# A change to a kernel

A Trainium2 kernel in raw Bass. Each change is traced through the code before it is run; then its result is given, and at the end why.

## The inputs

The reference program's inputs, by name, type and shape:

~~~text
x: float32 [8, 112, 256]
ctx_512: float32 [8, 375, 128]
L0_attn_Wih_q: float32 [1024, 256]
L0_attn_Whh_q: float32 [1024, 256]
L0_attn_b_q: float32 [1024]
L0_attn_Wih_k: float32 [1024, 256]
L0_attn_Whh_k: float32 [1024, 256]
L0_attn_b_k: float32 [1024]
L0_attn_Wq1: float32 [64, 256]
L0_attn_bq1: float32 [64]
L0_attn_Wq2: float32 [1024, 64]
L0_attn_bq2: float32 [1024]
L0_attn_Wk1: float32 [64, 256]
L0_attn_bk1: float32 [64]
L0_attn_Wk2: float32 [256, 64]
L0_attn_bk2: float32 [256]
L0_attn_Wv: float32 [256, 256]
L0_attn_bv: float32 [256]
L0_attn_Wo: float32 [256, 1024]
L0_xattn_Wq: float32 [256, 256]
L0_xattn_bq: float32 [256]
L0_xattn_Wk: float32 [128, 256]
L0_xattn_bk: float32 [256]
L0_xattn_Wv: float32 [128, 256]
L0_xattn_bv: float32 [256]
L0_ffn_w_gate: int32 [768, 256]
L0_ffn_w_up: int32 [768, 256]
L0_ffn_w_down: int32 [256, 768]
L1_attn_Wq: float32 [256, 256]
L1_attn_bq: float32 [256]
L1_attn_Wk: float32 [256, 256]
L1_attn_bk: float32 [256]
L1_attn_Wv: float32 [256, 256]
L1_attn_bv: float32 [256]
L1_attn_Wo: float32 [256, 256]
L1_attn_bo: float32 [256]
L1_xattn_Wq: float32 [256, 256]
L1_xattn_bq: float32 [256]
L1_xattn_Wk: float32 [128, 256]
L1_xattn_bk: float32 [256]
L1_xattn_Wv: float32 [128, 256]
L1_xattn_bv: float32 [256]
L1_xattn_Wo: float32 [256, 256]
L1_xattn_bo: float32 [256]
L1_ffn_gate_w: float32 [9, 256]
L1_ffn_dyn_gate_w: float32 [8, 128, 256]
L1_ffn_dyn_up_w: float32 [8, 128, 256]
L1_ffn_dyn_down_w: float32 [8, 256, 128]
L1_ffn_sh_gate_w: float32 [1, 512, 256]
L1_ffn_sh_up_w: float32 [1, 512, 256]
L1_ffn_sh_down_w: float32 [1, 256, 512]
L2_attn_Wq: float32 [256, 1024]
L2_attn_Wk: float32 [256, 512]
L2_attn_Wv: float32 [256, 512]
L2_attn_Wo: float32 [1024, 256]
L2_xattn_ln1_g: float32 [256]
L2_xattn_ln1_b: float32 [256]
L2_xattn_ln2_g: float32 [256]
L2_xattn_ln2_b: float32 [256]
L2_xattn_a1_wq: float32 [16, 256, 32]
L2_xattn_a1_wk: float32 [16, 256, 32]
L2_xattn_a1_wv: float32 [16, 256, 32]
L2_xattn_a1_li1_w: float32 [512, 256]
L2_xattn_a1_li1_b: float32 [256]
L2_xattn_a1_lnx_g: float32 [256]
L2_xattn_a1_lnx_b: float32 [256]
L2_xattn_a1_lny_g: float32 [256]
L2_xattn_a1_lny_b: float32 [256]
L2_xattn_a1_ln3_g: float32 [256]
L2_xattn_a1_ln3_b: float32 [256]
L2_xattn_a1_li2_w: float32 [256, 1024]
L2_xattn_a1_li2_b: float32 [1024]
L2_xattn_a1_li3_w: float32 [1024, 256]
L2_xattn_a1_li3_b: float32 [256]
L2_xattn_a2_wq: float32 [16, 256, 32]
L2_xattn_a2_wk: float32 [16, 128, 32]
L2_xattn_a2_wv: float32 [16, 128, 32]
L2_xattn_a2_li1_w: float32 [512, 256]
L2_xattn_a2_li1_b: float32 [256]
L2_xattn_a2_lnx_g: float32 [256]
L2_xattn_a2_lnx_b: float32 [256]
L2_xattn_a2_lny_g: float32 [128]
L2_xattn_a2_lny_b: float32 [128]
L2_xattn_a2_ln3_g: float32 [256]
L2_xattn_a2_ln3_b: float32 [256]
L2_xattn_a2_li2_w: float32 [256, 1024]
L2_xattn_a2_li2_b: float32 [1024]
L2_xattn_a2_li3_w: float32 [1024, 256]
L2_xattn_a2_li3_b: float32 [256]
L2_ffn_w1_w: float32 [1024, 256]
L2_ffn_w1_s: float32 [1024]
L2_ffn_w2_w: float32 [1024, 256]
L2_ffn_w2_s: float32 [1024]
L2_ffn_h1_w: float32 [1024, 1024]
L2_ffn_h1_s: float32 [1024]
L2_ffn_h2_w: float32 [1024, 1024]
L2_ffn_h2_s: float32 [1024]
L2_ffn_w3_w: float32 [256, 1024]
L2_ffn_w3_s: float32 [256]
L3_attn_Wp: float32 [256, 40]
L3_attn_bp: float32 [40]
L3_attn_Wv: float32 [256, 256]
L3_attn_Wo: float32 [256, 256]
L3_xattn_Wq: float32 [256, 256]
L3_xattn_Wkv: float32 [512, 128]
L3_xattn_Wo: float32 [256, 256]
L3_ffn_gate_w: float32 [1024, 256]
L3_ffn_up_w: float32 [1024, 256]
L3_ffn_down_w: float32 [256, 1024]
L3_ffn_s_in: float32 [1]
L3_ffn_s_in_down: float32 [1]
~~~

## The kernel

This version passes the check below. Parts that the changes do not touch are left out, as marked.

~~~python
import numpy as np
import concourse.bass as bass
import concourse.mybir as mybir
from concourse.alu_op_type import AluOpType as ALU
F32 = mybir.dt.float32
BF16 = mybir.dt.bfloat16
I32 = mybir.dt.int32
ACT = mybir.ActivationFunctionType
AX = mybir.AxisListType.X
P = 128
B, S, D = 8, 112, 256
T = B * S
KD = D // P
CK, CD = 375, 128
CC = 3
CR = CK // CC
HALF = B // 2
HT = HALF * S
# ... lines 19 to 22 left out
    def __init__(self, nc, stack, name, step=1):
        self.sem = stack.enter_context(nc.semaphore(name))
        self.step, self.sent, self.base = step, 0, 0
    def up(self):
        self.sent += self.step
        return self.sem, self.step
    def __call__(self, n):
        return self.sem, self.base + n * self.step
    def now(self):
        return self.sem, self.sent
    def count(self):
        return (self.sent - self.base) // self.step
class Signals:
    def __init__(self, nc, stack):
        self.every = []
        def new(name):
            self.every.append(Signal(nc, stack, name))
            return self.every[-1]
        self.stage_done = new("stage_done")
        self.vstep = new("vstep")
# ... lines 43 to 50 left out
        self.q_ready = new("q_ready")
        self.qm_ready = new("qm_ready")
        self.k_full = new("k_full")
        self.k_ready = new("k_ready")
        self.v_full = new("v_full")
        self.v_ready = new("v_ready")
        self.sc_full = new("sc_full")
        self.masked = new("masked")
        self.nmax_ready = new("nmax_ready")
        self.exp_done = new("exp_done")
        self.pt_full = new("pt_full")
        self.pt_v = new("pt_v")
# ... lines 63 to 85 left out
        self.gates_sum = new("gates_sum")
        self.gates_in = new("gates_in")
        self.act_sig = new("act_sig")
        self.act_tanh = new("act_tanh")
        self.cell_ready = new("cell_ready")
        self.tc_ready = new("tc_ready")
        self.h_parts = new("h_parts")
        self.h_kept = new("h_kept")
# ... lines 94 to 110 left out
        self.agree_read = new("agree_read")
        self.wq_ready = new("wq_ready")
# ... lines 113 to 118 stand in the diff
    def rebase(self):
        for signal in self.every:
            signal.base = signal.sent
class Region:
    def __init__(self, mem, start, words):
        self.mem, self.start, self.at, self.end = mem, start, start, start + words
    def take(self, *dims, dt=F32, parts=P):
        n = int(np.prod(dims))
        words = n if dt in (F32, I32) else (n + 1) // 2
        a = self.mem[0:parts, self.at:self.at + words]
        self.at += words
        assert self.at <= self.end, (self.at, self.end)
        if dt is not F32:
            a = a.bitcast(dt)
        names = "abcde"[:len(dims)]
        if len(dims) > 1:
            a = a.rearrange(f"p ({' '.join(names)}) -> p {' '.join(names)}",
                            **{c: d for c, d in zip(names, dims)})
        return a
    def rest(self):
        return Region(self.mem, self.at, self.end - self.at)
def buffers(*regions):
    regions = [r.rest() for r in regions]
    def take(*dims, dt=F32, parts=P):
        n = int(np.prod(dims))
        n = n if dt is not BF16 else (n + 1) // 2
        for r in regions:
            if r.at + n <= r.end:
                return r.take(*dims, dt=dt, parts=parts)
        raise AssertionError(("no room for", dims))
    return take
class Core:
    def __init__(self, nc, stack, ins, layouts, out):
        self.nc, self.stack, self.ins, self.layouts, self.out = nc, stack, ins, layouts, out
# ... lines 153 to 155 left out
        mem = stack.enter_context(nc.sbuf_tensor("memory", [P, words], F32))
        ps = stack.enter_context(nc.psum_tensor("banks", [P, 8, 512], F32))
        self.mem, self.banks = mem, ps
        self.bank = lambda n, parts=P, cols=512: ps[0:parts, n, 0:cols]
# ... lines 160 to 166 left out
        self.A = Region(mem, whole.at, 22528)
        whole.at += 22528
        self.Bm = Region(mem, whole.at, 15360)
# ... lines 170 to 172 left out
        self.stats = self.small.take(16, parts=S)
        self.minus_half = self.small.take(1)
        self.stats4 = self.small.take(HALF, 12, parts=S)
        self.ctx = Signal(nc, stack, "ctx_landed", 16)
        self.s.every.append(self.ctx)
        self.bank_free = {}
        self.at = {}
        self.ring, self.ring_at = (), 0
    def load(self, pack, region):
# ... lines 182 to 185 left out
        for name, shape in self.layouts[pack]:
            arrays[name] = region.take(*shape, dt=dt)
        dst = self.mem[:, first:region.at]
        self.nc.sync.dma_start(dst if dt is F32 else dst.bitcast(dt), self.ins[pack]).then_inc(*landed.up())
        return arrays
    def fill(self, n, read):
        if n in self.bank_free:
            self.nc.tensor.wait_ge(*self.bank_free[n])
        self.bank_free[n] = read
    def next_bank(self, key, read):
        n = self.ring[self.ring_at % len(self.ring)]
        self.ring_at += 1
        self.fill(n, read)
        self.at[key] = n
        return n
    def project(self, out, weights, acts):
        n = len(weights)
        for i in range(n):
            ins = self.nc.tensor.matmul(out, weights[i], acts[i], start=i == 0, stop=i == n - 1)
        return ins
# ... lines 206 to 222 left out
class Slots:
    def __init__(self, pieces, gaps):
        self.pieces, self.gaps, self.i = pieces, gaps, 0
    def next(self):
        n, i, gaps = len(self.pieces), self.i, self.gaps
        self.i += 1
        assert self.i <= gaps, (self.i, gaps)
        return self.pieces[-(-n * i // gaps):-(-n * (i + 1) // gaps)]
def start(k):
    nc, s = k.nc, k.s
    SP, PE, A, V, G = nc.sync, nc.tensor, nc.scalar, nc.vector, nc.gpsimd
# ... lines 234 to 245 left out
    nc, s, V, st = k.nc, k.s, k.nc.vector, k.stats4
# ... lines 247 to 265 left out
    s, G, st = k.s, k.nc.gpsimd, k.stats4
# ... lines 267 to 270 left out
    s, PE = k.s, k.nc.tensor
# ... lines 272 to 280 left out
class Attention:
    H, nk, hd = 16, S, 16
# ... lines 283 to 285 left out
    share = 1.0
    near = False
    prologue, epilogue = (), ()
    out_tiles = KD
    key_step, v_bias, bo = 1, True, False
# ... lines 291 to 294 left out
        self.G = self.H // self.Q
# ... lines 296 to 305 left out
        self.P_both = [take(self.Q, self.nk, parts=S) for _ in range(2)]
# ... lines 307 to 312 left out
        for kind, i in self.prologue:
# ... lines 314 to 333 left out
        for kind, i in self.epilogue:
# ... lines 335 to 350 left out
    def wait_prologue(self, b):
        s, PE = self.s, self.nc.tensor
        PE.wait_ge(*s.qm_ready(b + 1))
        PE.wait_ge(*s.k_ready(self.k_pieces * (b + 1)))
# ... lines 355 to 373 left out
        k, s, PE = self.k, self.s, self.nc.tensor
        H, Q, G, C, nk, hd = self.H, self.Q, self.G, self.C, self.nk, self.hd
        k.ring, k.ring_at = self.ring, 0
        self.pe_begin()
        for step, b, i in self.order():
# ... lines 379 to 477 left out
    def wait_keys(self, b):
        self.nc.tensor.wait_ge(*self.s.xT_ready(b + 1))
    def key_source(self):
        return [self.xT[:, j, :] for j in range(KD)]
    def act(self):
        k, s, A = self.k, self.s, self.nc.scalar
        H, Q, G, C, nk = self.H, self.Q, self.G, self.C, self.nk
        self.act_begin()
        for step, b, i in self.order():
# ... lines 487 to 529 left out
    def dve(self):
        k, s, nc, V = self.k, self.s, self.nc, self.nc.vector
        H, Q, G, C, nk, hd = self.H, self.Q, self.G, self.C, self.nk, self.hd
        self.dve_begin()
        for step, b, i in self.order():
# ... lines 535 to 538 left out
                V.tensor_reduce(u["nmax"][:, n:n + 1], k.bank((b * H + n) % 3, S, nk), AX, ALU.max,
                                negate=True).then_inc(*s.nmax_ready.up())
# ... lines 541 to 561 left out
                V.tensor_reduce(u["nmax"][:, n:n + Q], src, AX, ALU.max, negate=True).then_inc(*s.nmax_ready.up())
# ... lines 563 to 638 left out
            elif step == "v":
                (at, rows), F = self.chunks[i], self.w_v.shape[2]
                V.wait_ge(*s.v_full(C * b + i + 1))
                bk = k.bank(k.at["v", b, i], rows, F)
# ... lines 643 to 648 left out
        s, V = self.s, self.nc.vector
# ... lines 650 to 658 left out
    def dve_value(self, u, i, rows, bk):
        s, V = self.s, self.nc.vector
        if self.v_bias is None:
            V.tensor_copy(u["v"][0:rows, i, :], bk).then_inc(*s.v_ready.up())
        else:
            V.tensor_tensor(u["v"][0:rows, i, :], bk, self.v_bias[0:rows, :], ALU.add).then_inc(*s.v_ready.up())
    def dve_finish(self, b, u, y):
        s, V, x = self.s, self.nc.vector, self.k.x[:, b, :]
# ... lines 667 to 673 left out
        s, V, st = self.s, self.nc.vector, self.k.stats
# ... lines 675 to 681 left out
        s, V, st = self.s, self.nc.vector, self.k.stats
        V.wait_ge(*s.rstd_ready(s.stat_ready.count()))
        return V.tensor_scalar(dst, src, st[:, 6:7], st[:, 9:10], ALU.subtract, ALU.mult)
    def dve_turned(self, pt):
        self.nc.vector.tensor_copy(self.xT, pt).then_inc(*self.s.xT_ready.up())
    def pool(self):
        k, s, G = self.k, self.s, self.nc.gpsimd
        self.pool_begin()
        norms = 0
        for step, b, i in self.order():
# ... lines 692 to 697 left out
            elif step == "qm":
                G.wait_ge(*s.q_ready(b + 1))
# ... lines 700 to 707 left out
    def pool_more(self, step, b, i, u):
        pass
class Tiled(Attention):
# ... lines 711 to 717 left out
        self.par = self.hd == 16
    def head(self, g, r):
        return 8 * (g // 2) + 2 * r + g % 2 if self.par else 4 * g + r
    def take_tiled(self, take, bufs):
        self.take_common(take, bufs)
        self.R, self.inv = take(self.tiles, S), take(self.H * self.hd, parts=S)
    def order(self):
        groups = [(b, g) for b in range(B) for g in range(4)]
# ... lines 726 to 755 stand in the diff
    def slot(self, u, g, r):
        rows = slice(32 * r, 32 * r + 32)
# ... lines 758 to 785 stand in the diff
        elif step == "values4":
            g, gi = i, 4 * b + i
            PT_sb = self.PT_both[gi % 2]
            t, m = divmod(g, 2) if self.par else (g, 0)
            if g == 0:
                PE.wait_ge(*s.v_ready(CC * (b + 1)))
                k.fill(6, s.oT_ready(b + 1))
            PE.wait_ge(*s.pt_v(2 * (gi + 1)))
            PE.wait_ge(*s.pt_a(gi + 1))
            for c in range(CC):
                for r in range(4):
# ... lines 797 to 800 left out
                    ins = PE.matmul(k.banks[32 * r:32 * r + 32, 6, t * S:(t + 1) * S], v,
                                    PT_sb[0:CR, c, r * S:(r + 1) * S], start=c == 0 and m == 0,
                                    stop=c == CC - 1 and (m == 1 or not self.par))
            ins.then_inc(*s.val_full.up())
        elif step == "inverse":
            PE.wait_ge(*s.inv_ready(b + 1))
            bank = k.next_bank(("inverse", b), s.r_ready(b + 1))
# ... lines 808 to 828 stand in the diff
                A.wait_ge(*s.val_full(gi - 1))
            A.copy(self.PT_both[gi % 2][0:CR, c, :], k.bank(4 + (CC * gi + c) % 2, CR, 4 * S)).then_inc(*s.pt_a.up())
        elif step == "inverse":
            A.wait_ge(*s.r_full(b + 1))
            if b:
                A.wait_ge(*s.oT_ready(b))
            A.copy(self.R.rearrange("p t s -> p (t s)"),
                   k.bank(k.at["inverse", b], P, self.tiles * S)).then_inc(*s.r_ready.up())
        else:
            super().act_more(step, b, i, u)
# ... lines 839 to 866 stand in the diff
    def __init__(self, k):
        self.k, self.nc, self.s = k, k.nc, k.s
        GT = self.GT
        self.w = k.load("l0a", k.A)
        k.after_pack = k.A.at
# ... lines 872 to 890 stand in the diff
        self.act()
        self.pool()
        self.k.close_stage()
    def pe(self):
        k, s, PE, GT, w, whh = self.k, self.s, self.nc.tensor, self.GT, self.w, self.whh
        for half in range(2):
            norm_half_pe(k, self.xn, half)
        PE.wait_ge(*k.landed["l0a"].now())
        for half in range(2):
            PE.wait_ge(*s.xT_ready(2 * half + 2))
            for n in range(2 * GT):
                l, g = divmod(n, GT)
                at = 2 * GT * half + n
                k.fill(at % 4, s.gates_sum(at + 1))
                k.project(k.bank(at % 4, P, HT), [w["wih"][:, l, j, g * P:(g + 1) * P] for j in range(KD)],
                          [k.xnT[:, j, half * HALF:(half + 1) * HALF, :] for j in range(KD)]).then_inc(*s.up_full.up())
        PE.wait_ge(*s.gates_sum(4 * GT))
        PE.wait_ge(*s.whh_a(4))
# ... lines 909 to 941 stand in the diff
            norm_half_pool(k, half)
        G.wait_ge(*k.landed["l0a_whh"].now())
        for l in range(2):
            G.wait_ge(*s.whh_a(2 * l + 1))
            G.tensor_tensor(self.raw[:, l], self.raw[:, l], self.whh[:, 0, l], ALU.subtract).then_inc(*s.whh_g.up())
            G.wait_ge(*s.whh_a(2 * l + 2))
            G.wait_ge(*s.whh_g(2 * l + 1))
# ... lines 949 to 956 stand in the diff
            norm_half_dve(k, half, k.x, self.xn, k.xnT[:, :, half * HALF:(half + 1) * HALF, :], half)
        V.wait_ge(*k.landed["l0a_bias"].now())
        for half in range(2):
            for n in range(2 * GT):
# ... lines 961 to 1009 stand in the diff
    out_tiles = 8
    k_pieces = 1
    prologue = (("hid", 0), ("hid", 1), ("queries", 0), ("queries", 1), ("keys", 0), ("v", 0))
    epilogue = (("oT", 0), ("oT", 1), ("y", 0))
# ... lines 1014 to 1017 left out
        self.w, self.bias, self.hs = lstm.w, lstm.bias, lstm.hs
        take = buffers(Region(k.mem, k.Bm.start, 5000), Region(k.mem, k.after_pack, k.A.start + 22528 - k.after_pack))
# ... lines 1020 to 1022 left out
        self.take_common(take, [dict(qm=take(8, 2, S), kT=take(4, S), v=take(1, D, parts=S)) for _ in range(2)])
        self.w_v, self.v_bias, self.w_out = self.w["wv"], self.bias["bv"], self.w["wo"]
# ... lines 1025 to 1028 left out
    def wait_prologue(self, b):
        s, PE = self.s, self.nc.tensor
        PE.wait_ge(*s.q_ready(2 * b + 2))
        PE.wait_ge(*s.k_ready(b + 1))
    def wait_keys(self, b):
        self.batch = b
    def key_source(self):
        return [self.k.xnT[:, j, self.batch, :] for j in range(KD)]
    def pe_more(self, step, b, i, u):
        k, s, PE, w = self.k, self.s, self.nc.tensor, self.w
        if step == "hid":
            bank = k.next_bank(("hid", b, i), s.hid_ready(2 * b + i + 1))
            k.project(k.bank(bank, 64, S), [w[("wq1", "wk1")[i]][:, j, :] for j in range(KD)],
                      [self.hs[:, i, j, b, :] for j in range(KD)]).then_inc(*s.hid_full.up())
# ... lines 1043 to 1058 left out
        k, s, V = self.k, self.s, self.nc.vector
# ... lines 1060 to 1066 left out
        k, s, V = self.k, self.s, self.nc.vector
# ... lines 1068 to 1084 left out
class CrossL0(Attention):
    H, nk, hd = 1, CK, D
    scale, qm, k_pieces = 1.0, None, KD
    prologue = (("stats", 0), ("xn", 0), ("xT", 0), ("k", 0), ("k", 1), ("v", 0), ("v", 1), ("v", 2), ("q", 0))
    epilogue = (("add", 0),)
# ... lines 1090 to 1092 left out
        take = buffers(k.work, k.extra, k.extra_b)
        self.xn, self.xT, self.ctx = take(D, parts=S), take(KD, S), take(CK)
        self.o = take(D, parts=S)
        self.take_common(take, [dict(q=take(KD, S), kT=take(KD, CK), v=take(CC, D)) for _ in range(2)])
        self.w_q, self.q_bias, self.w_k, self.k_bias = w["wq"], w["bq"], w["wk"], w["bk"]
        self.w_v, self.v_bias = w["wv"], w["bv"]
    def sp(self):
        k, s, SP = self.k, self.s, self.nc.sync
        for b in range(B):
            if b:
                SP.wait_ge(*s.v_ready(CC * b))
            SP.dma_start(self.ctx, k.ins["ctxT"][b]).then_inc(*k.ctx.up())
# ... lines 1105 to 1112 left out
    def wait_keys(self, b):
        self.nc.tensor.wait_ge(*self.k.ctx(b + 1))
    def key_source(self):
        return [self.ctx]
    def wait_prologue(self, b):
        s, PE = self.s, self.nc.tensor
        PE.wait_ge(*s.q_ready(b + 1))
        PE.wait_ge(*s.k_ready(KD * (b + 1)))
# ... lines 1121 to 1125 left out
        s, V, x = self.s, self.nc.vector, self.k.x[:, b, :]
        if step == "add":
            V.wait_ge(*s.o_ready(b + 1))
            V.tensor_tensor(x, x, self.o, ALU.add).then_inc(*s.x_ready.up())
# ... lines 1130 to 1143 stand in the diff
        self.k_bias, self.v_bias, self.bo = w.get("bk"), w.get("bv"), w.get("bo")
        self.parity = take(2)
        self.q_bias = take(2, KD) if "bq" in w else None
# ... lines 1147 to 1155 stand in the diff
        self.nc.scalar.wait_ge(*self.k.landed[self.pack].now())
    def dve_begin(self):
        k, s, V = self.k, self.s, self.nc.vector
        V.wait_ge(*k.landed[self.pack].now())
        V.tensor_reduce(self.parity, k.rows16.rearrange("p (r m) -> p m r", m=2), AX, ALU.add).then_inc(*s.vstep.up())
        V.wait_ge(*s.vstep.now())
        V.tensor_scalar(self.parity, self.parity, self.scale, None, ALU.mult).then_inc(*s.vstep.up())
# ... lines 1163 to 1165 left out
        if self.q_bias is not None:
            for m in range(2):
                ins = V.tensor_scalar(self.q_bias[:, m, :], self.w["bq"], self.parity[:, m:m + 1], None, ALU.mult)
# ... lines 1169 to 1177 stand in the diff
            if self.q_bias is None:
                ins = V.tensor_scalar(u["q"][:, m], ps, self.parity[:, m:m + 1], None, ALU.mult)
            else:
                ins = V.scalar_tensor_tensor(out=u["q"][:, m], in0=ps, scalar=self.parity[:, m:m + 1],
                                             in1=self.q_bias[:, m, :].unsqueeze(2).broadcast_to([P, KD, S]),
                                             op0=ALU.mult, op1=ALU.add)
        ins.then_inc(*s.q_ready.up())
    def dve_value(self, u, i, rows, bk):
        s, V = self.s, self.nc.vector
        of = lambda a, m: a.rearrange("p (n m d) -> p n m d", m=2, d=16)[:, :, m, :]
        for m in range(2):
            if self.v_bias is None:
                ins = V.tensor_copy(of(u["v"][0:rows, i, m, :], m), of(bk, m))
            else:
                ins = V.tensor_tensor(of(u["v"][0:rows, i, m, :], m), of(bk, m), of(self.v_bias[0:rows, :], m), ALU.add)
        ins.then_inc(*s.v_ready.up())
class L1Attn(Attention):
    H, nk, hd = 16, S, 16
    scale, k_pieces, key_step, spread, share, near = 0.25, 1, 2, True, 0.6, True
    prologue = (("stats", 0), ("xn", 0), ("xT", 0), ("k", 0), ("q", 0), ("qm", 0), ("v", 0), ("near", 0))
    epilogue = (("oT", 0), ("y", 0))
    def __init__(self, k):
        super().__init__(k)
        w = self.w = k.packs["l1a"]
        take = buffers(k.work, k.extra, k.extra_b)
        self.xn, self.xT, self.q = take(D, parts=S), take(KD, S), take(KD, S)
        self.o, self.oT = take(D, parts=S), take(KD, S)
        self.q_bias, self.y_sb = take(KD), take(D, parts=S)
        self.take_common(take, [dict(qm=take(self.H, S), kT=take(KD, S), v=take(1, D, parts=S), near=take(D, parts=S))
                                for _ in range(2)])
        self.qm = k.rows16
        self.w_q, self.w_k, self.w_v, self.w_out = w["wq"], w["wk"], w["wv"], w["wo"]
        self.k_bias, self.v_bias, self.bo = w["bk"], w["bv"], w["bo"]
# ... lines 1211 to 1214 left out
    def dve_begin(self):
        s, V = self.s, self.nc.vector
        V.wait_ge(*self.k.landed["l1a"].now())
        V.tensor_scalar(self.q_bias, self.w["bq"], self.scale, None, ALU.mult).then_inc(*s.vstep.up())
# ... lines 1219 to 1221 left out
    def pe_more(self, step, b, i, u):
        k, s, PE = self.k, self.s, self.nc.tensor
        if step == "near":
            PE.wait_ge(*s.v_ready(b + 1))
# ... lines 1226 to 1229 left out
        k, s, V = self.k, self.s, self.nc.vector
# ... lines 1231 to 1233 left out
class L2Attn(Attention):
    H, nk, hd = 8, S, P
# ... lines 1236 to 1238 left out
    prologue = (("stats", 0), ("xn", 0), ("xT", 0), ("rot", 0), ("rot", 1), ("rot", 2), ("v", 0))
    epilogue = (("oT", 0), ("oT", 1), ("y", 0))
# ... lines 1241 to 1245 left out
        take = buffers(k.work, k.extra)
        self.xn, self.xT = take(D, parts=S), take(KD, S)
        self.o, self.oT = take(self.H * P, parts=S), take(self.H, S)
        self.tmp = take(2, 4, S)
        self.take_common(take, [dict(q=take(self.H, S), kT=take(self.KV, S), v=take(1, self.KV * P, parts=S))
                                for _ in range(2)])
        self.w_v, self.w_out = w["wv"], w["wo"]
# ... lines 1253 to 1257 left out
    def wait_prologue(self, b):
        self.nc.tensor.wait_ge(*self.s.rot_ready(3 * (b + 1)))
# ... lines 1260 to 1266 left out
        k, s, PE = self.k, self.s, self.nc.tensor
# ... lines 1268 to 1277 left out
    def dve_more(self, step, b, i, u):
        k, s, V, rope, tmp = self.k, self.s, self.nc.vector, self.rope, self.tmp
        if step == "rot":
            dst, slot = self.turned(u, i)
# ... lines 1282 to 1292 left out
    def pool_more(self, step, b, i, u):
        s, G = self.s, self.nc.gpsimd
        if step == "rot":
            dst, slot = self.turned(u, i)
            G.wait_ge(*s.q_ready(3 * b + i + 1))
            G.tensor_tensor(dst, dst, self.tmp[:, slot], ALU.add).then_inc(*s.rot_ready.up())
class L2Block(Attention):
    H, hd = 16, 32
    scale, spread = float(np.float32(32) ** np.float32(-0.5)), True
# ... lines 1302 to 1320 left out
        k, s, PE = self.k, self.s, self.nc.tensor
# ... lines 1322 to 1344 left out
    def dve_more(self, step, b, i, u):
# ... lines 1346 to 1348 left out
        elif step == "xm":
            xm = self.base(b)
# ... lines 1351 to 1366 left out
class L2Block1(L2Block):
    nk = S
    k_pieces, key_step = 1, 4
    lib, ln, ln3 = 4, 0, 8
    prologue = (("ln", 0), ("xm", 0), ("stats", 0), ("xn", 0), ("xT", 0), ("q", 0), ("qm", 0), ("k", 0), ("v", 0))
    epilogue = (("oT", 0), ("y", 0), ("stats3", 0), ("xn3", 0), ("xT3", 0))
# ... lines 1373 to 1388 left out
    def key_source(self):
        return [self.yT[:, j, :] for j in range(KD)]
    def dve_turned(self, pt):
        self.dve_scaled(self.xT, pt, 0, 2)
        self.dve_scaled(self.yT, pt, 4, 6).then_inc(*self.s.xT_ready.up())
class L2Block2(L2Block, Tiled):
    nk, spread, qm = CK, False, None
# ... lines 1396 to 1402 stand in the diff
        take = buffers(Region(k.mem, k.after_acc, k.work.end - k.after_acc), k.a_hi, Region(k.mem, k.Bm.start, 8192))
        self.xn, self.xT, self.xo, self.xl = take(D, parts=S), take(KD, S), take(D, parts=S), take(D, parts=S)
        self.oT, self.ctx = take(4, S), take(CC, P)
        self.cn, self.cT, self.xms = take(CC, P), take(CK), [take(D, parts=S) for _ in range(3)]
# ... lines 1407 to 1415 left out
    def sp(self):
        k, s, SP = self.k, self.s, self.nc.sync
        for b in range(B):
            if b:
                SP.wait_ge(*s.cn_ready(b))
            SP.dma_start(self.ctx[0:CR].rearrange("p c n -> p (c n)"), k.ins["ctxN"][b]).then_inc(*k.ctx.up())
    def dve_turned(self, pt):
        self.dve_scaled(self.xT, pt, 12, 14).then_inc(*self.s.xT_ready.up())
    def wait_keys(self, b):
        self.nc.tensor.wait_ge(*self.s.cT_ready(b + 1))
    def key_source(self):
        return [self.cT]
# ... lines 1428 to 1437 left out
    def dve_more(self, step, b, i, u):
        k, s, V, cst, ctx = self.k, self.s, self.nc.vector, self.cst, self.ctx
        if step == "cstat":
            V.wait_ge(*k.ctx(b + 1))
# ... lines 1442 to 1450 left out
            V.tensor_scalar(cst[0:CR, :, 8], cst[0:CR, :, 7], EPS, None, ALU.add).then_inc(*s.ctx_stat.up())
# ... lines 1452 to 1461 left out
        else:
            super().dve_more(step, b, i, u)
    def pool_more(self, step, b, i, u):
        s, G, cst = self.s, self.nc.gpsimd, self.cst
        if step == "cstat":
# ... lines 1467 to 1472 stand in the diff
    prologue = (("stats", 0), ("xn", 0), ("xT", 0), ("paths", 0), ("right", 0), ("v", 0))
    epilogue = (("oT", 0), ("y", 0))
    bo = v_bias = None
    R = 8 * DEPTH
    AGREE_BANKS = (0, 1, 6)
# ... lines 1478 to 1505 left out
    def pe_more(self, step, b, i, u):
        k, s, PE = self.k, self.s, self.nc.tensor
        if step == "paths":
            PE.wait_ge(*s.xT_ready(b + 1))
            bank = k.next_bank(("paths", b), s.path_ready(b + 1))
            k.project(k.bank(bank, self.R, S), [self.w["wp"][:, j, :] for j in range(KD)],
                      self.key_source()).then_inc(*s.path_full.up())
# ... lines 1513 to 1525 left out
    def act_more(self, step, b, i, u):
        k, s, A = self.k, self.s, self.nc.scalar
        if step == "paths":
            A.wait_ge(*s.path_full(b + 1))
            A.activation(u["left"][0:self.R, :], k.bank(k.at["paths", b], self.R, S), ACT.Tanh,
                         bias=self.bp[0:self.R, :], scale=0.5).then_inc(*s.path_ready.up())
    def dve_more(self, step, b, i, u):
# ... lines 1533 to 1536 left out
        elif step == "agree":
# ... lines 1538 to 1540 left out
            part = k.bank(self.AGREE_BANKS[d % 3], S, 4 * S).rearrange("p (h s) -> p h s", h=4)
# ... lines 1542 to 1558 left out
    def pool_more(self, step, b, i, u):
        s, G = self.s, self.nc.gpsimd
        if step == "right":
            G.wait_ge(*s.path_ready(b + 1))
            self.rights(G, u, 1).then_inc(*s.right_g.up())
class Gated:
    HALF_BANKS = (0, 2, 4)
# ... lines 1566 to 1671 left out
    def copy(self, out, a):
        self.V.wait_ge(*self.s.vstep.now())
        self.V.tensor_copy(out, a).then_inc(*self.s.vstep.up())
# ... lines 1675 to 1684 left out
class L1Ffn:
    E, TOP, CAP = 8, 4, 140
    def __init__(self, k):
# ... lines 1688 to 1690 left out
        E = self.E
# ... lines 1692 to 2201 left out
def run_stage(k, name):
# ... lines 2203 to 2225 left out
    elif name == "l2_xattn":
        L2Block1(k).run()
        w, f = k.packs["l2x"], k.packs["l2x_rows"]
        row = lambda n: f["rows"][0:S, n, :]
# ... lines 2230 to 2254 left out
def lay_out(i):
# ... lines 2256 to 2260 left out
    def row(b):
# ... lines 2262 to 2270 left out
    packs["consts"] = {
# ... lines 2272 to 2278 left out
        "ones": np.ones((P, S), np.float32),
# ... lines 2280 to 2286 stand in the diff
    packs["l0a"] = {
# ... lines 2288 to 2357 left out
    ctx = f("ctx_512")
# ... lines 2359 to 2376 left out
~~~

## The check

Each version is built for the chip and then run in the instruction-level simulator with its race detector on. The run must end, and the outputs must be finite and agree with the reference within bounds. A version can fail by a data race, a semaphore race, a deadlock, NaN or inf, wrong values, a read of memory that it has not written, or a refusal by the build. The simulator fills memory that was never written with NaN and refuses most reads of bytes that still belong to an earlier tile. The race detector takes semaphore waits and drains, with what follows from them, as order. Queue order serves between TensorE's matmuls and transposes, except in the row-tile case below; on another engine it does not order a compute instruction's write after an earlier compute instruction's read, whatever the distance. It also counts as data races, when nothing orders them, two engines on one PSUM bank and 32-partition quadrant, reads included; two matmuls from different row tiles of one tiling mode into one bank and quadrant; and two Pool instructions in which different Q7 cores both read or both write the same 16 partitions, the cores being counted from each operand's start partition. A wait on an engine's compute instruction covers its earlier compute instructions. Most reads of SBUF or PSUM bytes last written under another tensor's name are refused, padding included.

## Change 1, to the kernel above

~~~diff
--- before.py
+++ after.py
@@ -113,6 +113,11 @@
         self.tp16_full = new("tp16_full")
         self.tp16_done = new("tp16_done")
         self.quant_ready = new("quant_ready")
+        self.h_hi = new("h_hi")
+        self.h_mid = new("h_mid")
+        self.xw_in = new("xw_in")
+        self.whh_scaled = new("whh_scaled")
+        self.share_ready = new("share_ready")
         self.inv_ready = new("inv_ready")
         self.r_full = new("r_full")
         self.r_ready = new("r_ready")
@@ -726,30 +731,32 @@
         for kind, i in self.prologue:
             yield kind, 0, i
         yield "four", 0, 0
+        yield "low", 0, 0
+        yield "high", 0, 0
         for at, (b, g) in enumerate(groups):
-            if g == 0:
-                pieces = [(kind, b + 1, i) for kind, i in self.prologue if b + 1 < B]
-                last = [(kind, b - 1, i) for kind, i in self.epilogue if b > 0]
-                third = len(pieces) // 3
-                early, late = Slots(pieces[:third], 4), Slots(last + pieces[third:], 8)
-            gap = (early.next, late.next, late.next, tuple)[g]
+            pieces = [[(kind, b + ahead, i) for kind, i, ahead in gap if 0 <= b + ahead < B] for gap in self.plan[g]]
             after = groups[at + 1] if at + 1 < len(groups) else None
             if after:
                 yield "four", *after
             yield "turn4", b, (g, 0)
-            yield from gap()
+            if after:
+                yield "low", *after
+            if b and g == 1:
+                yield "norm", b - 1, 0
+            yield from pieces[0]
             yield "turn4", b, (g, 1)
-            yield from gap()
+            yield from pieces[1]
+            if after:
+                yield "high", *after
             yield "turn4", b, (g, 2)
-            yield from gap()
+            yield from pieces[2]
             if at:
                 yield "values4", *groups[at - 1]
-            if b and g == 0:
-                yield "norm", b - 1, 0
             if g == 3:
-                yield "inverse", b, 0
-            yield from gap()
+                yield "share", b, 0
+            yield from pieces[3]
         yield "values4", B - 1, 3
+        yield "inverse", B - 1, 0
         yield "norm", B - 1, 0
         for kind, i in self.epilogue:
             yield kind, B - 1, i
@@ -758,28 +765,28 @@
         if self.par:
             return u["q"][rows, g % 2, g // 2, :], u["kT"][rows, g // 2, :]
         return u["q"][rows, g, :], u["kT"][rows, g, :]
-    def wait_prologue(self, b):
-        s, PE = self.s, self.nc.tensor
-        PE.wait_ge(*s.q_ready(b + 1))
-        PE.wait_ge(*s.k_ready(self.k_pieces * (b + 1)))
     def pe_more(self, step, b, i, u):
         k, s, PE = self.k, self.s, self.nc.tensor
         if step == "four":
             if i == 0:
-                self.wait_prologue(b)
+                PE.wait_ge(*s.q_ready(b + 1))
+            if i == 0 or not self.par or i == 2:
+                PE.wait_ge(*s.k_ready(self.k_pieces * b + (i // 2 if self.par else i) + 1))
             for bank in range(4):
                 k.fill(bank, s.exp_done(16 * b + 4 * i + bank + 1))
+            for bank in range(4):
                 q, kT = self.slot(u, i, bank)
                 ins = PE.matmul(k.bank(bank, S, CK), q, kT, start=True, stop=True)
-            ins.then_inc(*s.sc_full.up())
+                if bank % 2:
+                    ins.then_inc(*s.sc_full.up())
         elif step == "turn4":
             (g, c), gi = i, 4 * b + i[0]
             P_sb, bank = self.P_both[gi % 2], 4 + (CC * gi + c) % 2
             PE.wait_ge(*s.exp_done(16 * b + 4 * g + 4))
-            if c == 1:
+            if c == 0:
                 k.fill(bank, s.pt_a(gi + 1))
             else:
-                k.fill(bank, s.pt_v(2 * gi + c // 2 + 1))
+                k.fill(bank, s.pt_v(2 * gi + c))
             for r in range(4):
                 ins = k.tp(k.bank(bank, CR, 4 * S)[:, r * S:(r + 1) * S], P_sb[:, r, c * CR:(c + 1) * CR])
             ins.then_inc(*s.pt_full.up())
@@ -808,21 +815,34 @@
             for t in range(self.tiles):
                 ins = k.tp(k.bank(bank, P, self.tiles * S)[:, t * S:(t + 1) * S], self.inv[:, t * P:(t + 1) * P])
             ins.then_inc(*s.r_full.up())
+        elif step == "vv":
+            self.wait_keys(b)
+            src, w, F = self.key_source(), self.w_v, self.w_v.shape[2]
+            bank = k.next_bank(("v", b, 0), s.v_ready(CC * b + 2))
+            for c in range(2):
+                k.project(k.bank(bank, CR, 2 * F)[:, c * F:(c + 1) * F], [a[:, c * CR:(c + 1) * CR] for a in src],
+                          [w[:, j, :] for j in range(len(src))]).then_inc(*s.v_full.up())
         else:
             super().pe_more(step, b, i, u)
+    def act_weigh(self, u, b, i, r):
+        gi, n = 4 * b + i, self.head(i, r)
+        self.nc.scalar.activation(self.P_both[gi % 2][:, r, :], self.k.bank(r, S, CK), ACT.Exp,
+                                  bias=u["nmax"][:, 4 * i + r:4 * i + r + 1], scale=1.0,
+                                  accum_out=u["total"][:, n:n + 1]).then_inc(*self.s.exp_done.up())
     def act_more(self, step, b, i, u):
         k, s, A = self.k, self.s, self.nc.scalar
-        if step == "four":
+        if step == "low":
             gi = 4 * b + i
-            A.wait_ge(*s.nmax_ready(gi + 1))
+            A.wait_ge(*s.nmax_ready(2 * gi + 1))
             if gi >= 2:
                 A.wait_ge(*s.pt_full(CC * (gi - 1)))
-            for r in range(4):
-                n = self.head(i, r)
-                A.activation(self.P_both[gi % 2][:, r, :], k.bank(r, S, CK), ACT.Exp,
-                             bias=u["nmax"][:, 4 * i + r:4 * i + r + 1], scale=1.0,
-                             accum_out=u["total"][:, n:n + 1]).then_inc(*s.exp_done.up())
-        elif step == "turn4" and i[1] == 1:
+            self.act_weigh(u, b, i, 0)
+            self.act_weigh(u, b, i, 1)
+        elif step == "high":
+            A.wait_ge(*s.nmax_ready(2 * (4 * b + i) + 2))
+            self.act_weigh(u, b, i, 2)
+            self.act_weigh(u, b, i, 3)
+        elif step == "turn4" and i[1] == 0:
             (g, c), gi = i, 4 * b + i[0]
             A.wait_ge(*s.pt_full(CC * gi + c + 1))
             if gi >= 2:
@@ -839,28 +859,43 @@
     def dve_more(self, step, b, i, u):
         k, s, V = self.k, self.s, self.nc.vector
         if step == "four":
-            V.wait_ge(*s.sc_full(4 * b + i + 1))
-            V.tensor_reduce(u["nmax"][:, 4 * i:4 * i + 4], k.banks[0:S, 0:4, 0:CK], AX, ALU.max,
-                            negate=True).then_inc(*s.nmax_ready.up())
+            for h in range(2):
+                V.wait_ge(*s.sc_full(2 * (4 * b + i) + h + 1))
+                V.tensor_reduce(u["nmax"][:, 4 * i + 2 * h:4 * i + 2 * h + 2], k.banks[0:S, 2 * h:2 * h + 2, 0:CK], AX,
+                                ALU.max, negate=True).then_inc(*s.nmax_ready.up())
         elif step == "turn4":
             (g, c), gi = i, 4 * b + i[0]
-            if c != 1:
+            if c:
                 V.wait_ge(*s.pt_full(CC * gi + c + 1))
                 if gi >= 2:
                     V.wait_ge(*s.val_full(gi - 1))
                 V.tensor_copy(self.PT_both[gi % 2][0:CR, c, :],
                               k.bank(4 + (CC * gi + c) % 2, CR, 4 * S)).then_inc(*s.pt_v.up())
-        elif step == "inverse":
+        elif step == "share":
             V.wait_ge(*s.exp_done(16 * (b + 1)))
-            V.reciprocal(self.inv.rearrange("p (n d) -> p n d", n=16),
-                         u["total"][:, 0:16].unsqueeze(2).broadcast_to([S, 16, self.hd])).then_inc(*s.inv_ready.up())
+            V.reciprocal(u["inv"], u["total"]).then_inc(*s.share_ready.up())
         elif step == "norm":
             V.wait_ge(*s.val_full(4 * (b + 1)))
             V.wait_ge(*s.r_ready(b + 1))
             V.tensor_tensor(self.oT, k.bank(6, P, self.tiles * S).rearrange("p (t s) -> p t s", t=self.tiles), self.R,
                             ALU.mult).then_inc(*s.oT_ready.up())
+        elif step == "vv":
+            F = self.w_v.shape[2]
+            for c in range(2):
+                V.wait_ge(*s.v_full(CC * b + c + 1))
+                self.dve_value(u, c, CR, k.bank(k.at["v", b, 0], CR, 2 * F)[:, c * F:(c + 1) * F])
         else:
             super().dve_more(step, b, i, u)
+    def pool_more(self, step, b, i, u):
+        s, G = self.s, self.nc.gpsimd
+        if step == "share":
+            G.wait_ge(*s.share_ready(b + 1))
+            if b:
+                G.wait_ge(*s.r_full(b))
+            G.tensor_copy(self.inv.rearrange("p (n d) -> p n d", n=16),
+                          u["inv"].unsqueeze(2).broadcast_to([S, 16, self.hd])).then_inc(*s.inv_ready.up())
+        else:
+            super().pool_more(step, b, i, u)
 DEPTH = 5
 class Recurrence:
     GT = 8
@@ -872,19 +907,19 @@
         self.whh = k.A.take(3, 2, KD, GT * P, dt=BF16)
         self.raw = k.load("l0a_whh", k.A)["whh"]
         self.bias = k.load("l0a_bias", k.biases)
-        self.xW = Region(k.mem, k.Bm.start, 15360).take(2, S, GT, B)
+        self.xW = Region(k.mem, k.Bm.start, 15360).take(2, S, GT * B)
         wk = k.work.rest()
         self.hs = wk.take(2, KD, B, S)
         self.xn = wk.take(HALF, D, parts=S)
-        self.gates = wk.take(2, GT, B)
-        self.cell = wk.take(2, KD, B)
-        self.prod = wk.take(2, 2, KD, B)
-        self.tc = wk.take(2, KD, B)
-        self.h = wk.take(2, KD, B)
-        self.left = wk.take(2, KD, B)
-        self.hp = wk.take(2, 2, 3, KD, B, dt=BF16)
-        self.bank = [k.bank(l, P, 3 * GT * B).rearrange("p (s g b) -> p s g b", s=3, g=GT) for l in range(2)]
-        self.free = wk
+        self.sums = wk.take(2, GT * B)
+        self.gates = wk.take(2, 5, KD * B)
+        self.prod = wk.take(2, 2, KD * B)
+        self.tc = wk.take(2, KD * B)
+        self.h = wk.take(2, 3, KD * B)
+        self.upper = [self.h[:, l].rearrange("p s c -> p (s c)").bitcast(BF16).rearrange(
+            "p (s c two) -> p s c two", s=3, two=2)[:, :, :, 1] for l in range(2)]
+        flat = k.banks.rearrange("p n c -> p (n c)")
+        self.slots = [flat[:, 1024 * l + 320:1024 * l + 576].rearrange("p (s c) -> p s c", s=4) for l in range(2)]
     def run(self):
         self.dve()
         self.pe()
@@ -909,33 +944,46 @@
         PE.wait_ge(*s.whh_g(4))
         for t in range(S):
             for l in range(2):
-                PE.wait_ge(*s.h_parts(max(2 * t + l, 1)))
-                for g in range(GT):
-                    for j in range(KD):
-                        for part in range(3):
+                for part in (2, 1, 0):
+                    if part == 2:
+                        PE.wait_ge(*s.h_hi(max(2 * t + l, 1)))
+                    elif part == 1 and t:
+                        PE.wait_ge(*s.h_mid(2 * t + l - 1))
+                    elif part == 0 and t:
+                        PE.wait_ge(*s.h_parts(2 * t + l - 1))
+                    for g in range(GT):
+                        for j in range(KD):
                             ins = self.nc.tensor.matmul(
-                                self.bank[l][:, part:3, g, :], whh[:, part, l, j, g * P:(g + 1) * P],
-                                self.hp[:, t % 2, l, 0:3 - part, j, :], start=g == 0 and j == 0 and part == 0,
-                                stop=j == KD - 1 and part == 2, skip_group_check=True)
+                                self.slots[l][:, part:3, g * B:(g + 1) * B], whh[:, part, l, j, g * P:(g + 1) * P],
+                                self.upper[l][:, 0:3 - part, j * B:(j + 1) * B], start=part == 2 and g == 0 and j == 0,
+                                stop=j == KD - 1 and part == 0, skip_group_check=True)
                 ins.then_inc(*s.gates_full.up())
     def act(self):
         k, s, A = self.k, self.s, self.nc.scalar
         A.wait_ge(*k.landed["l0a_whh"].now())
         for l in range(2):
+            A.activation(self.raw[:, l, :, 0:6 * P], self.raw[:, l, :, 0:6 * P], ACT.Copy, scale=0.25)
+            A.activation(self.raw[:, l, :, 6 * P:8 * P], self.raw[:, l, :, 6 * P:8 * P], ACT.Copy,
+                         scale=0.5).then_inc(*s.whh_scaled.up())
+        for l in range(2):
+            A.wait_ge(*s.whh_scaled(l + 1))
             A.copy(self.whh[:, 0, l], self.raw[:, l]).then_inc(*s.whh_a.up())
             A.wait_ge(*s.whh_g(2 * l + 1))
             A.copy(self.whh[:, 1, l], self.raw[:, l]).then_inc(*s.whh_a.up())
+        A.wait_ge(*s.gates_sum(4 * self.GT))
+        for l in range(2):
+            self.act_input(0, l)
         for t in range(S):
             for l in range(2):
-                g = self.gates[:, l]
                 A.wait_ge(*s.gates_in(2 * t + l + 1))
-                A.activation(g[:, 0:6, :], g[:, 0:6, :], ACT.Sigmoid).then_inc(*s.act_sig.up())
-                A.activation(g[:, 6:8, :], g[:, 6:8, :], ACT.Tanh).then_inc(*s.act_tanh.up())
-                if l:
-                    A.wait_ge(*s.cell_ready(2 * t + 1))
-                    A.activation(self.tc[:, 0], self.cell[:, 0], ACT.Tanh).then_inc(*s.tc_ready.up())
-                    A.wait_ge(*s.cell_ready(2 * t + 2))
-                    A.activation(self.tc[:, 1], self.cell[:, 1], ACT.Tanh).then_inc(*s.tc_ready.up())
+                A.activation(self.gates[:, l, 1:5, :].rearrange("p g c -> p (g c)"), self.sums[:, l],
+                             ACT.Tanh).then_inc(*s.act_tanh.up())
+                if t + 1 < S:
+                    self.act_input(t + 1, l)
+                A.wait_ge(*s.cell_ready(2 * t + l + 1))
+                A.activation(self.tc[:, l], self.gates[:, l, 0], ACT.Tanh, scale=0.5).then_inc(*s.tc_ready.up())
+    def act_input(self, t, l):
+        self.nc.scalar.copy(self.slots[l][:, 3, :], self.xW[:, l, t, :]).then_inc(*self.s.xw_in.up())
     def pool(self):
         k, s, G = self.k, self.s, self.nc.gpsimd
         for half in range(2):
@@ -949,8 +997,9 @@
             G.tensor_tensor(self.whh[:, 2, l], self.raw[:, l], self.whh[:, 1, l], ALU.subtract).then_inc(*s.whh_g.up())
         for t in range(S):
             for l in range(2):
-                G.wait_ge(*s.h_parts(2 * t + l + 2))
-                G.tensor_copy(self.hs[:, l, :, :, t], self.h[:, l]).then_inc(*s.h_kept.up())
+                G.wait_ge(*s.h_hi(2 * t + l + 2))
+                G.tensor_scalar(self.hs[:, l, :, :, t], self.h[:, l, 0].rearrange("p (k b) -> p k b", k=KD), 0.5, None,
+                                ALU.mult).then_inc(*s.h_kept.up())
     def dve(self):
         k, s, V, GT = self.k, self.s, self.nc.vector, self.GT
         for half in range(2):
@@ -961,49 +1010,50 @@
                 l, g = divmod(n, GT)
                 at = 2 * GT * half + n
                 V.wait_ge(*s.up_full(at + 1))
-                V.tensor_scalar(self.xW[:, l, :, g, half * HALF:(half + 1) * HALF].rearrange("p t b -> p b t"),
-                                k.bank(at % 4, P, HT).rearrange("p (b t) -> p b t", b=HALF),
-                                self.bias["b_lstm"][:, n:n + 1], None, ALU.add).then_inc(*s.gates_sum.up())
-        V.memset(self.cell, 0.0)
-        V.memset(self.hp, 0.0).then_inc(*s.h_parts.up())
-        V.wait_ge(*s.h_parts(1))
-        V.wait_ge(*s.gates_sum(4 * GT))
-        before = 4 * GT
+                dst = self.xW[:, l].rearrange("p t (g b) -> p g b t", g=GT)[:, g, half * HALF:(half + 1) * HALF, :]
+                V.tensor_scalar(dst, k.bank(at % 4, P, HT).rearrange("p (b t) -> p b t", b=HALF),
+                                self.bias["b_lstm"][:, n:n + 1], 0.5 if g < 6 else 1.0, ALU.add,
+                                ALU.mult).then_inc(*s.gates_sum.up())
+        V.memset(self.gates, 0.0)
+        V.memset(self.h, 0.0).then_inc(*s.h_hi.up())
+        V.wait_ge(*s.h_hi(1))
         for t in range(S):
-            self.dve_gates(t, 0, before)
+            self.dve_gates(t, 0)
+            if t:
+                self.dve_left(t - 1, 1)
             self.dve_cells(t, 0)
-            self.dve_gates(t, 1, before)
+            self.dve_gates(t, 1)
             self.dve_state(t, 0)
+            self.dve_left(t, 0)
             self.dve_cells(t, 1)
             self.dve_state(t, 1)
-    def dve_gates(self, t, l, before):
+    def dve_gates(self, t, l):
         s, V = self.s, self.nc.vector
+        V.wait_ge(*s.xw_in(2 * t + l + 1))
         V.wait_ge(*s.gates_full(2 * t + l + 1))
-        V.tensor_reduce(self.gates[:, l].rearrange("p g b -> p (g b)"),
-                        self.bank[l].rearrange("p s g b -> p (g b) s"), AX, ALU.add).then_inc(*s.gates_sum.up())
-        V.wait_ge(*s.gates_sum(before + 2 * t + l + 1))
-        V.tensor_tensor(self.gates[:, l], self.gates[:, l], self.xW[:, l, t], ALU.add).then_inc(*s.gates_in.up())
+        V.tensor_reduce(self.sums[:, l], self.slots[l].rearrange("p s c -> p c s"), AX,
+                        ALU.add).then_inc(*s.gates_in.up())
     def dve_cells(self, t, l):
-        s, V, gates, prod = self.s, self.nc.vector, self.gates, self.prod
-        V.wait_ge(*s.act_sig(2 * t + l + 1))
-        V.tensor_tensor(prod[:, l, 0], gates[:, l, 2:4, :], self.cell[:, l], ALU.mult)
+        s, V, gates, prod = self.s, self.nc.vector, self.gates[:, l], self.prod[:, l]
         V.wait_ge(*s.act_tanh(2 * t + l + 1))
-        V.tensor_tensor(prod[:, l, 1], gates[:, l, 0:2, :], gates[:, l, 6:8, :], ALU.mult).then_inc(*s.vstep.up())
+        V.scalar_tensor_tensor(out=prod, in0=gates[:, 1:3, :], scalar=1.0, in1=gates[:, 0:5:4, :], op0=ALU.add,
+                               op1=ALU.mult).then_inc(*s.vstep.up())
         V.wait_ge(*s.vstep.now())
-        V.tensor_tensor(self.cell[:, l], prod[:, l, 0], prod[:, l, 1], ALU.add).then_inc(*s.cell_ready.up())
+        V.scalar_tensor_tensor(out=gates[:, 0], in0=prod[:, 0], scalar=0.5, in1=prod[:, 1], op0=ALU.mult,
+                               op1=ALU.add).then_inc(*s.cell_ready.up())
     def dve_state(self, t, l):
-        s, V, h, left = self.s, self.nc.vector, self.h, self.left
-        hp, o, tc = self.hp[:, (t + 1) % 2, l], self.gates[:, l, 4:6, :], self.tc[:, l]
+        s, V = self.s, self.nc.vector
         V.wait_ge(*s.tc_ready(2 * t + l + 1))
         if t:
             V.wait_ge(*s.h_kept(2 * t + l - 1))
-        V.tensor_tensor(hp[:, 0], o, tc, ALU.mult)
-        V.tensor_tensor(h[:, l], o, tc, ALU.mult).then_inc(*s.vstep.up())
-        V.wait_ge(*s.vstep.now())
-        V.tensor_tensor(hp[:, 1], h[:, l], hp[:, 0], ALU.subtract)
-        V.tensor_tensor(left[:, l], h[:, l], hp[:, 0], ALU.subtract).then_inc(*s.vstep.up())
-        V.wait_ge(*s.vstep.now())
-        V.tensor_tensor(hp[:, 2], left[:, l], hp[:, 1], ALU.subtract).then_inc(*s.h_parts.up())
+        V.scalar_tensor_tensor(out=self.h[:, l, 0], in0=self.gates[:, l, 3], scalar=1.0, in1=self.tc[:, l], op0=ALU.add,
+                               op1=ALU.mult).then_inc(*s.h_hi.up())
+    def dve_left(self, t, l):
+        s, V, h, upper = self.s, self.nc.vector, self.h[:, l], self.upper[l]
+        V.wait_ge(*s.h_hi(2 * t + l + 2))
+        V.tensor_tensor(h[:, 1], h[:, 0], upper[:, 0], ALU.subtract).then_inc(*s.h_mid.up())
+        V.wait_ge(*s.h_mid(2 * t + l + 1))
+        V.tensor_tensor(h[:, 2], h[:, 1], upper[:, 1], ALU.subtract).then_inc(*s.h_parts.up())
 class L0Attn(Attention):
     H, nk, hd = 16, S, 64
     o_banks = (6, 7)
@@ -1130,14 +1180,18 @@
 class Cross(Tiled):
     hd = 16
     scale, k_pieces, qm = 0.25, KD, None
-    prologue = (("stats", 0), ("xn", 0), ("k", 0), ("k", 1), ("xT", 0), ("q", 0), ("v", 0), ("v", 1), ("v", 2))
+    prologue = (("stats", 0), ("xn", 0), ("k", 0), ("xT", 0), ("q", 0), ("k", 1), ("vv", 0))
+    plan = (((("v", 2, 0), ("stats", 0, 1)), (), (("xn", 0, 1), ("inverse", 0, -1)), ()),
+            ((("xT", 0, 1),), (), (("k", 0, 1),), ()),
+            ((("q", 0, 1),), (), (("k", 1, 1),), ()),
+            ((("y", 0, -1),), (), (("vv", 0, 1),), ()))
     epilogue = (("y", 0),)
     def __init__(self, k, pack):
         super().__init__(k)
         self.pack = pack
         w = self.w = k.packs[pack]
         take = buffers(k.work, k.extra, k.extra_b)
-        self.xn, self.xT, self.ctx = take(D, parts=S), take(KD, S), take(CK)
+        self.xn, self.xT, self.ctx = take(D, parts=S), take(KD, S), take(2, CK)
         self.oT, self.y_sb = take(KD, S), take(D, parts=S)
         self.take_tiled(take, [dict(q=take(2, KD, S), kT=take(KD, CK), v=take(CC, 2, D)) for _ in range(2)])
         self.w_q, self.w_k, self.w_v, self.w_out = w["wq"], w["wk"], w["wv"], w["wo"]
@@ -1147,9 +1201,9 @@
     def sp(self):
         k, s, SP = self.k, self.s, self.nc.sync
         for b in range(B):
-            if b:
-                SP.wait_ge(*s.v_ready(CC * b))
-            SP.dma_start(self.ctx, k.ins["ctxT"][b]).then_inc(*k.ctx.up())
+            if b > 1:
+                SP.wait_ge(*s.v_ready(CC * (b - 1)))
+            SP.dma_start(self.ctx[:, b % 2, :], k.ins["ctxT"][b]).then_inc(*k.ctx.up())
     def pe_begin(self):
         self.nc.tensor.wait_ge(*self.k.landed[self.pack].now())
     def act_begin(self):
@@ -1169,9 +1223,10 @@
         ins.then_inc(*s.vstep.up())
         V.wait_ge(*s.vstep.now())
     def wait_keys(self, b):
+        self.batch = b
         self.nc.tensor.wait_ge(*self.k.ctx(b + 1))
     def key_source(self):
-        return [self.ctx]
+        return [self.ctx[:, self.batch % 2, :]]
     def dve_query(self, b, u, ps):
         s, V = self.s, self.nc.vector
         for m in range(2):
@@ -1396,7 +1451,12 @@
     k_pieces = 4
     lib, ln, ln3 = 6, 2, 16
     prologue = (("cstat", 0), ("ln", 0), ("cn", 0), ("xm", 0), ("cT", 0), ("stats", 0), ("k", 0), ("xn", 0), ("k", 1),
-                ("xT", 0), ("k", 2), ("q", 0), ("k", 3), ("v", 0), ("v", 1), ("v", 2))
+                ("xT", 0), ("k", 2), ("q", 0), ("v", 0))
+    plan = (((("inverse", 0, -1), ("cstat", 0, 1)), (("v", 1, 0), ("ln", 0, 1)), (("k", 3, 0), ("xm", 0, 1)),
+             (("stats", 0, 1),)),
+            ((("v", 2, 0), ("xn", 0, 1)), (("xT", 0, 1),), (("cn", 0, 1), ("cT", 0, 1)), ()),
+            ((("q", 0, 1),), (("y", 0, -1),), (("k", 0, 1), ("stats3", 0, -1)), ()),
+            ((("k", 1, 1), ("xn3", 0, -1)), (("xT3", 0, -1),), (("k", 2, 1),), (("v", 0, 1),)))
     epilogue = (("y", 0), ("stats3", 0), ("xn3", 0), ("xT3", 0))
     def __init__(self, k):
         super().__init__(k)
@@ -1467,6 +1527,8 @@
             G.wait_ge(*s.ctx_stat(b + 1))
             G.tensor_tensor(cst[0:CR, :, 9], cst[0:CR, :, 8], self.k.minus_half[0:CR, :].broadcast_to([CR, CC]),
                             ALU.pow).then_inc(*s.ctx_rstd.up())
+        else:
+            super().pool_more(step, b, i, u)
 class L3Attn(Attention):
     H, nk, hd = 8, S, 32
     agree, spread = True, True
@@ -2280,7 +2342,7 @@
         "turn8": row(c32(8 - np.arange(8))),
         "spread": pad(c32((1.0 - 0.6) * near.T)),
     }
-    order = [0, 1, 3, 2]
+    order = [1, 0, 3, 2]
     gates = lambda w: w.reshape(4, D, -1)[order].reshape(4 * D, -1)
     both = lambda n: np.stack([inout(gates(f(f"L0_attn_{n}_q")).T), inout(gates(f(f"L0_attn_{n}_k")).T)], 1)
     wk2 = f("L0_attn_Wk2").reshape(4, 64, 64)
~~~

### Trace

1. The diff in order.
 - Signals: adds `h_hi`, `h_mid`, `xw_in`, `whh_scaled`, `share_ready`.
 - `Tiled.order`: replaces the `Slots` split by a `plan`; adds steps "low", "high", "share"; moves "inverse" and "norm".
 - `Tiled.pe_more`: per-piece key waits, two `sc_full` increments per group, swapped turn4 owners, new "vv" step with two value chunks in one bank.
 - `Tiled.act_more`/`dve_more`/`pool_more`: exps in two pairs, maxima in two pairs, reciprocal into `u["inv"]`, Pool broadcast, DVE half of "vv".
 - `Recurrence`: `gates` [2,5,16], `h` [2,3,16], `upper` view, `slots` over banks 0/1 and 2/3, tanh-only gates, scaled weights, split `dve_left`.
 - `Cross`: prologue, plan, `ctx` doubled, `sp` wait shifted.
 - `L2Block2`: prologue, plan, `pool_more` fallthrough.
 - `lay_out`: gate order [1,0,3,2].

2. Do the recurrence slots keep engines off each other's banks? `1024 * l + 320` to `+576` in four slots of 64 words: for l=0, slots 0 to 2 are words 320..511 of bank 0, and slot 3 is words 0..63 of bank 1. For l=1 they are banks 2 and 3. PE writes `part:3`, so only bank 0 or 2; ACT writes slot 3, bank 1 or 3. DVE reads both after `xw_in(2t+l+1)` and `gates_full(2t+l+1)`. ACT's next write there follows `gates_in(2t+l+1)`; PE's next write follows `h_hi(2t+l+2)`, which is after that reduce. These are ordered.

3. Do the accumulation bits give the right sums? Part 2, g=0, j=0 starts and clears the bank's bits, as the Trainium skill's page on PSUM states. Slot 2 is overwritten column by column and then added to. Part 1 finds slot 1 clear and slot 2 set; part 0 finds slot 0 clear. Each product of weight part p and state part q lands in slot p+q, and the reduce adds slot 3, the input. The sums are right.

4. Do the state counts match? `h_hi`: the memset makes 1, and state (t,l) makes 2t+l+2. PE at (t,l) needs (t-1,l), which is 2t+l, as written. At t=0 both layers wait for 1. `h_mid` and `h_parts` from `dve_left(t,l)` reach 2t+l+1; PE at (t,l) waits for 2t+l-1, that of (t-1,l). Middle trip t=5, l=1: `h_parts(10)` is left(4,1), which DVE issues at t=5 after `dve_gates(5,0)`. `dve_gates(5,0)` needs PE (5,0), which needs only left(4,0), count 9. There is no cycle. At t=111 left(111,1) is never issued, and no printed line waits for it.

5. Are the rewrites on DVE ordered by waits? `h[:, 0]` is read by the first op of `dve_left`, whose `h_mid` DVE waits for. The second op goes through `h_parts`, PE and `gates_full` before state (t+1,l). `prod` is reused after `cell_ready`, ACT, `tc_ready`. Pool's read of `h` closes with `h_kept(2t+l-1)`. `gates` is zeroed before the memset whose `h_hi(1)` is awaited, and that wait covers it.

6. Is the arithmetic kept? Order f,i,o,g puts f,i,o,g at gates 1..4, and slot 0 holds 2c. (tanh(f/2)+1)·2c = 4fc, halved to 2fc; (tanh(i/2)+1)·g = 2ig. The sum is 2c'. `scale=0.5` gives tanh(c'), and h is stored doubled. Weight scales 0.25 and 0.5 undo that doubling, and `hs` takes 0.5. The input is scaled 0.5 for g<6. The values agree. Raw scaling is ordered to the copies by `whh_scaled(l+1)`.

7. Scores and turns: `sc_full(2gi+1)` comes on the bank 1 matmul, after bank 0. DVE reads banks 0 and 1 while PE fills 2 and 3; ACT reads 0 and 1 after `nmax_ready(2gi+1)` while DVE is on 2 and 3. Disjoint banks. Turns: c=0 goes to ACT with `pt_a(gi+1)`, c=1 and 2 to DVE with `pt_v(2gi+1)` and `pt_v(2gi+2)`. For gi=1: banks 5,4,5, each fill waiting for its previous reader. These counts hold.

8. Key pieces: Cross waits for 2b+1 at i=0 and 2b+2 at i=2, matching `kT[rows, g // 2]`. Block2 has k3(b) in gap (0,2), before "four" (b,3), issued at the start of g=2. This closes. The creation of `u["inv"]` and its width are in left-out lines.

9. "vv" in Cross. `F` is 256 (`v=take(CC, 2, D)`, `v_bias` over D), so `2 * F` is 512 words, exactly one 2 KiB bank. PE takes one bank: `bank = k.next_bank(("v", b, 0), s.v_ready(CC * b + 2))`. Then for c=0 it projects into columns 0..255 and increments `v_full` to 3b+1; for c=1 it projects into columns 256..511 and increments to 3b+2. Between the two projects PE has no wait.

10. Who reads that bank meanwhile? DVE: `V.wait_ge(*s.v_full(CC * b + c + 1))`, then `dve_value` on columns `c * F:(c + 1) * F` of `k.bank(k.at["v", b, 0], CR, 2 * F)`. At b=0, c=0 the wait is for `v_full` 1. Once it passes, DVE reads columns 0..255 on partitions 0..124. PE's c=1 matmuls, `KD`-independent since `key_source` has one element, write columns 256..511 on partitions 0..124 of the same bank. Does anything order them? The bank's `fill` wait precedes c=0; `v_ready(3b+2)` is awaited only by the bank's next user; `v_full(3b+2)` is awaited by DVE only after its c=0 reads are issued. Nothing joins the c=0 reads to the c=1 matmul.

11. Do disjoint columns save it? The Trainium skill's page on PSUM says a TensorE write and a VectorE read of one bank and quadrant at once collide even at disjoint columns, and asks for a guard by bank and quadrant. All four quadrants are shared here. The check counts this as a data race. It recurs for b=0..7. The stored data of columns 0..255 would survive the c=1 start itself: it clears bits only, and group 0 is complete.

12. Remaining places. `ctx` halves: load b waits for `v_ready(3(b-1))`, covering batch b-2's three value chunks in the same half. `inv`: Pool waits for `r_full(b)` before rewriting. "norm" (b-1) at g=1 follows "inverse" (b-1) at g=0, and `values4` of (b,0), which fills bank 6, comes after it in order at g=1. These close. The Block2 reuse of `cT` lies in left-out lines.

13. Weighing: the recurrence and turn changes close on their waits. The "vv" pair leaves the first DVE read of a bank unordered with the second PE write to it, already in the first Cross prologue, independently of any unseen line. A race on one PSUM bank is the expected first failure.

Verdict before the run: it fails with a data race (chance of passing: 4 in 100).

### Result

The version failed with a semaphore race.

~~~text
SemaphoreRace: PE (I-20702) waits for semaphore $183 ctx_landed >= 144, which can be met by SP (I-23254) (incremented it to 144) and also by SP (I-23255) (incremented it to 160): on hardware the wait may pass after either.
~~~

## Trying a fix

PE's wait for `ctx_landed` 144 can be met by SP's increment to 144 or its next one, to 160. Each load adds 16; 144 fits `k.ctx(1)` in a `Cross` stage whose base is 128, after eight earlier loads. `if b > 1` lets loads 0 and 1 start with nothing between them. Later, `v_ready(CC * (b - 1))` covers batch b-2 only, so load b-1 may still be in flight. Load b must follow load b-1's landing; `ctx(b)`, awaited by SP, supplies that and keeps both halves of `ctx`. `L2Block2.sp` awaits `cn_ready(b)`, likely after that batch's landing. Separately, steps 9 to 11 hold: DVE's first "vv" read needs `v_full(CC * b + 2)`, because PE still writes that bank. This wait is also mended.

~~~diff
--- before.py
+++ after.py
@@ -882,6 +882,6 @@
         elif step == "vv":
             F = self.w_v.shape[2]
+            V.wait_ge(*s.v_full(CC * b + 2))
             for c in range(2):
-                V.wait_ge(*s.v_full(CC * b + c + 1))
                 self.dve_value(u, c, CR, k.bank(k.at["v", b, 0], CR, 2 * F)[:, c * F:(c + 1) * F])
         else:
@@ -1202,4 +1202,6 @@
         k, s, SP = self.k, self.s, self.nc.sync
         for b in range(B):
+            if b:
+                SP.wait_ge(*k.ctx(b))
             if b > 1:
                 SP.wait_ge(*s.v_ready(CC * (b - 1)))
~~~

Every load after the first now follows the full count of its predecessor, so no later increment can stand in for it. SP waits only on a load already issued, and PE issues both "vv" projects without a wait between them, so neither wait can deadlock. No count or space total changes. The remaining risk is a fault in left-out lines or in the new plans of `Cross` and `L2Block2` that the first message hid. Chance of passing: 82 in 100.

The patched version passed the check.

The run confirms that the patched version passes the check; it was not run on a chip. The `ctx` wait cures the reported fault and keeps both halves of `self.ctx`, but gives up having two loads in flight. The "vv" wait gives up DVE's first value read beside PE's second project; no run tested this hunk alone, so its need rests on steps 9 to 11. The origin of base 128 is inferred, as are `L2Block2`'s left-out lines.

## Why change 1 failed

The deciding rule is on the Trainium skill's DMA page: each load adds its 16 in pieces as engines finish, so with two in flight early pieces of the second can complete the count while the first is still landing. Before, `SP.wait_ge(*s.v_ready(CC * b))` held load b until batch b-1's values, themselves behind `ctx(b)`. A chip can be harmed: that page reports stale partitions observed on trn2, in one test program.

The trace in hindsight. Step 12 went wrong. It reads "`ctx` halves: load b waits for `v_ready(3(b-1))`", and tests only whether a half is free to overwrite. It takes for granted that `ctx(b + 1)` still means that load b landed.

Steps 9 to 11 found another hazard, which stands by the check's bank rule and the PSUM page. The message does not report it, and no run shows whether the detector would. The patched version lacks it, because DVE there waits for `v_full(CC * b + 2)` before reading the bank.

Step 13 therefore named the wrong fault as the first failure: it weighed only the "vv" pair, because step 12 had already called the `ctx` loads closed.

To carry over. When a change double-buffers a DMA destination and loosens the issuing queue's wait, check the completion semaphore as well as the buffer. If two loads can be in flight on one semaphore, a wait for the first one's total does not show that it landed.
